# A change to a kernel

A Trainium2 kernel in Tile for eight cores. Each change is traced through the code before it is run; then its result is given, and at the end why.

## The inputs

From the reference program:

~~~python
kernel_name = 'mk_decoder_postln_d1_seqx_r8_318ab6'
~~~

The reference program's inputs, by name, type and shape, before any split over the cores:

~~~text
x: bfloat16 [16, 256, 128]
ctx_1024: bfloat16 [16, 64, 128]
L0_attn_Wq: bfloat16 [128, 128]
L0_attn_bq: bfloat16 [128]
L0_attn_Wk: bfloat16 [128, 128]
L0_attn_bk: bfloat16 [128]
L0_attn_Wv: bfloat16 [128, 128]
L0_attn_bv: bfloat16 [128]
L0_attn_Wo: bfloat16 [128, 128]
L0_attn_bo: bfloat16 [128]
L0_attn_gamma: bfloat16 [128]
L0_attn_beta: bfloat16 [128]
L0_xattn_Wq: bfloat16 [128, 1024]
L0_xattn_Wk: bfloat16 [128, 1024]
L0_xattn_Wv: bfloat16 [128, 1024]
L0_xattn_Wo: bfloat16 [1024, 128]
L0_ffn_w_gate: bfloat16 [352, 128]
L0_ffn_w_up: bfloat16 [352, 128]
L0_ffn_w_down: bfloat16 [128, 352]
~~~

## The kernel

This version passes the check below. Lines that stand in the diff are not repeated here, as marked.

~~~python
import numpy as np
import ml_dtypes
import concourse.tile as tile
from concourse import bass, mybir
F32 = mybir.dt.float32
F32R = mybir.dt.float32r
BF = mybir.dt.bfloat16
F16 = mybir.dt.float16
I32 = mybir.dt.int32
U16 = mybir.dt.uint16
AF = mybir.ActivationFunctionType
OP = mybir.AluOpType
AX = mybir.AxisListType
def input_shard_spec():
    s = (("core_a", "core_b", "hbm"), None, None)
# ... lines 16 to 30 stand in the diff
    cb_np, e_np = _consts()
    cb_d = nc.inline_tensor(cb_np)
    e_d = nc.inline_tensor(e_np)
    x, ctx = ins["x"], ins["ctx_1024"]
# ... lines 35 to 89 stand in the diff
        eps6 = sb([128, 1], F32, "eps6")
# ... lines 91 to 114 stand in the diff
        xT = [sb([128, 256], BF, f"xT{b}") for b in range(2)]
        v_s = [sb([128, 2, 128], F32R, f"v_s{b}") for b in range(2)]
        kn = [sb([128, 32, 8], F32R, f"kn{b}") for b in range(2)]
        qT = [sb([128, 256], F32R, f"qT{b}") for b in range(2)]
        xb = [sb([128, 256], F32, f"xb{b}") for b in range(2)]
        x1T = [sb([128, 256], F32R, f"x1T{b}") for b in range(2)]
# ... lines 121 to 238 stand in the diff
                src = a_p[:].rearrange("p (h b r) -> p b h r", b=2, r=64)
                dst = am[:, :, 4 * g : 4 * g + 4, :]
                if g % 2:
# ... lines 242 to 365 stand in the diff
            r3 = lambda a: a.rearrange("p (g e) -> p g e", e=16)
# ... lines 367 to 437 stand in the diff
                (recv,) = cc.sems
                cc.remote_dma_broadcast_einops(every[b][:], fin[b][:].rearrange("p t d -> p (t d)"), remote_sem=recv, repeat="R p f -> S p R f")
                cc.wait_inc(recv, 16, acquire=[every[b][:]])
            nc.sync.dma_start(
                out=outs[0].rearrange("(r b) (p i) d -> b p r (i d)", b=2, i=2)[b],
                in_=every[b][:],
            )
~~~

## The check

Each version is built for the chip and then run in the instruction-level simulator with its race detector on. The run must end, and the outputs must be finite and agree with the reference within bounds. A version can fail by a data race, a semaphore race, a deadlock, NaN or inf, wrong values, a read of memory that it has not written, or a refusal by the build. The simulator fills memory that was never written with NaN and refuses most reads of bytes that still belong to an earlier tile. Tile gives a tile its slot at its first write; tiles of one tag take their slots in the order in which the code first writes them, while other ready work may be reordered; a deadlock over slots is found when the kernel is built.

## Change 1, to the kernel above

~~~diff
--- before.py
+++ after.py
@@ -16,15 +16,24 @@
     return {"x": s, "ctx_1024": s}
 def _consts():
     eye = np.eye(128, dtype=np.float32)
-    b = np.zeros((128, 386), np.float32)
+    b = np.zeros((128, 416), np.float32)
     b[:, 0:128] = eye
     b[:, 128:256] = eye - 1.0 / 128.0
     b[:, 256:384] = np.kron(np.eye(16), np.ones((8, 8)))
-    b[:64, 384] = 1.0
-    b[64:, 385] = 1.0
-    e = np.kron(np.eye(16), np.ones((1, 64)))
+    for j in range(4):
+        b[:64, 384 + 10 * j] = 1.0
+        b[64:, 385 + 10 * j] = 1.0
+    e = -np.kron(np.eye(16), np.ones((1, 64)))
     return b.astype(ml_dtypes.bfloat16), e.astype(ml_dtypes.bfloat16)
 CH = ((0, 128), (128, 128), (256, 96))
+def _emit(streams):
+    live = [[t, i, g] for i, (t, g) in enumerate(streams)]
+    while live:
+        cur = min(live, key=lambda s: (s[0], s[1]))
+        try:
+            cur[0] += next(cur[2])
+        except StopIteration:
+            live.remove(cur)
 def kernel(tc: tile.TileContext, ins: dict, outs: list) -> None:
     nc = tc.nc
     V, S, G, T = nc.vector, nc.scalar, nc.gpsimd, nc.tensor
@@ -35,55 +44,54 @@
     with (
         tc.sbuf_pool(name="k", bufs=1) as kp,
         tc.sbuf_pool(name="w", bufs=2) as wp,
-        tc.tile_pool(name="pa", bufs=2, space=bass.MemoryType.PSUM) as pa,
-        tc.tile_pool(name="pm", bufs=2, space=bass.MemoryType.PSUM) as pm,
-        tc.tile_pool(name="pw", bufs=2, space=bass.MemoryType.PSUM) as pw,
+        tc.sbuf_pool(name="w4", bufs=3) as w4,
+        tc.tile_pool(name="pp", bufs=6, space=bass.MemoryType.PSUM) as pp,
+        tc.tile_pool(name="py", bufs=2, space=bass.MemoryType.PSUM) as py,
     ):
         def sb(shape, dt, name, pool=kp, **kw):
             return pool.tile(shape, dt, name=name, **kw)
         def tmp(shape, dt, name, tag):
-            return wp.tile(shape, dt, name=name, tag=tag)
-        def big(name, dt=F32, shape=(128, 1024)):
-            return pa.tile(list(shape), dt, name=name, tag="a")
-        def med(name, dt=F32, shape=(128, 512)):
-            return pm.tile(list(shape), dt, name=name, tag="m")
-        def wps(name, dt=F32, shape=(128, 512)):
-            return pw.tile(list(shape), dt, name=name, tag="w")
+            four = tag[:2] in ("hh", "en", "sg", "sl", "hq", "hT", "z2", "mv", "st", "lv") or tag == "h"
+            return (w4 if four else wp).tile(shape, dt, name=name, tag=tag)
+        def ps(name, dt=F32, shape=(128, 512)):
+            return pp.tile(list(shape), dt, name=name, tag="p")
         x_tok = [sb([128, 2, 128], BF, f"x_tok{b}") for b in range(2)]
-        cb = sb([128, 386], BF, "cb")
+        cb = sb([128, 416], BF, "cb")
         wk, wv, wq, wo = (sb([128, 128], BF, n) for n in ("wk", "wv", "wq", "wo"))
         rows = sb([4, 128], BF, "rows")
         bkv = sb([1, 256], BF, "bkv")
         ctx_t = sb([128, 128], BF, "ctx_t")
         xwq, xwk, xwv = (sb([128, 1024], BF, n) for n in ("xwq", "xwk", "xwv"))
         xwo = sb([128, 8, 128], BF, "xwo")
-        eb = sb([16, 1024], BF, "eb")
+        nege = sb([16, 1024], BF, "nege")
         wgu = sb([88, 8, 128], BF, "wgu")
         wdn = sb([128, 352], BF, "wdn")
         A_ = "L0_attn_"
         nc.sync.dma_start(x_tok[0][:], x[0].rearrange("(p i) d -> p i d", i=2))
-        nc.scalar.dma_start(cb[:], cb_d[:, :])
+        S.dma_start(cb[:], cb_d[:, :])
+        G.dma_start(bkv[:, 0:128], ins[A_ + "bk"][None, :])
         nc.sync.dma_start(wk[:], ins[A_ + "Wk"][:, :])
-        nc.scalar.dma_start(wv[:], ins[A_ + "Wv"][:, :])
-        nc.sync.dma_start(x_tok[1][:], x[1].rearrange("(p i) d -> p i d", i=2))
-        nc.scalar.dma_start(wq[:], ins[A_ + "Wq"][:, :])
+        S.dma_start(x_tok[1][:], x[1].rearrange("(p i) d -> p i d", i=2))
+        G.dma_start(bkv[:, 128:256], ins[A_ + "bv"][None, :])
+        nc.sync.dma_start(wv[:], ins[A_ + "Wv"][:, :])
+        S.dma_start(wq[:], ins[A_ + "Wq"][:, :])
         nc.sync.dma_start(ctx_t[:], ctx.rearrange("b r d -> (b r) d"))
-        nc.scalar.dma_start(wo[:], ins[A_ + "Wo"][:, :])
-        G.dma_start(bkv[:, 0:128], ins[A_ + "bk"][None, :])
-        G.dma_start(bkv[:, 128:256], ins[A_ + "bv"][None, :])
         nc.sync.dma_start(xwk[:], ins["L0_xattn_Wk"][:, :])
+        for i, n in enumerate(("bq", "bo", "gamma", "beta")):
+            G.dma_start(rows[i : i + 1, :], ins[A_ + n][None, :])
+        nc.sync.dma_start(wo[:], ins[A_ + "Wo"][:, :])
+        nc.sync.dma_start(wgu[:, 0:4, :], ins["L0_ffn_w_gate"].rearrange("(j p) k -> p j k", p=88))
         nc.sync.dma_start(xwq[:], ins["L0_xattn_Wq"][:, :])
+        nc.sync.dma_start(wgu[:, 4:8, :], ins["L0_ffn_w_up"].rearrange("(j p) k -> p j k", p=88))
         nc.sync.dma_start(xwv[:], ins["L0_xattn_Wv"][:, :])
         nc.sync.dma_start(xwo[:], ins["L0_xattn_Wo"].rearrange("(c p) f -> p c f", p=128))
-        for i, n in enumerate(("bq", "bo", "gamma", "beta")):
-            G.dma_start(rows[i : i + 1, :], ins[A_ + n][None, :])
-        G.dma_start(wgu[:, 0:4, :], ins["L0_ffn_w_gate"].rearrange("(j p) k -> p j k", p=88))
-        G.dma_start(wgu[:, 4:8, :], ins["L0_ffn_w_up"].rearrange("(j p) k -> p j k", p=88))
-        G.dma_start(wdn[:], ins["L0_ffn_w_down"][:, :])
-        nc.sync.dma_start(eb[:], e_d[:, :])
+        nc.sync.dma_start(wdn[:], ins["L0_ffn_w_down"][:, :])
+        nc.sync.dma_start(nege[:], e_d[:, :])
         S.preload_act_table_set("natural_log_exp_and_others")
         idb, cenb = cb[:, 0:128], cb[:, 128:256]
-        ones_b = sb([1, 512], BF, "ones_b")
+        junk = sb([128, 512], BF, "junk")
+        V.memset(junk[:], 0.0)
+        ones_b = sb([1, 128], BF, "ones_b")
         V.memset(ones_b[:], 1.0)
         ones_r = sb([1, 256], F32R, "ones_r")
         V.memset(ones_r[:].bitcast(F32), 1.0)
@@ -91,24 +99,25 @@
         V.memset(eps6[:], 1e-6)
         eps5 = sb([128, 1], F32, "eps5")
         V.memset(eps5[:], 1e-5)
-        nhalf = sb([128, 4], F32, "nhalf")
-        V.memset(nhalf[:], -0.5)
         avgr = sb([128, 128], F32R, "avgr")
         V.memset(avgr[:].bitcast(F32), 1.0 / 128.0)
+        kbd = sb([128, 8, 2, 128], F32R, "kbd")
+        vbd = sb([128, 8, 2, 2, 64], F32R, "vbd")
+        V.memset(kbd[0:64, :, 1, :].bitcast(F32), 0.0)
+        V.memset(kbd[64:128, :, 0, :].bitcast(F32), 0.0)
+        G.memset(vbd[0:64, :, :, 1, :].bitcast(F32), 0.0)
+        G.memset(vbd[64:128, :, :, 0, :].bitcast(F32), 0.0)
+        mask = sb([128, 128], F32, "mask")
+        G.tensor_copy(mask[:], cb[:, 256:384])
         cf = sb([128, 2, 128], F32, "cf")
         G.tensor_copy(cf[:].rearrange("p a d -> p (a d)"), cb[:, 0:256])
         idf, cenf = cf[:, 0], cf[:, 1]
         idr = cf[:, 0].bitcast(F32R)
-        mask = sb([128, 128], F32, "mask")
-        G.tensor_copy(mask[:], cb[:, 256:384])
-        esum = sb([128, 2], F16, "esum")
-        G.tensor_copy(esum[:], cb[:, 384:386])
-        kbd = sb([128, 8, 2, 128], F32R, "kbd")
-        vbd = sb([128, 8, 2, 2, 64], F32R, "vbd")
-        G.memset(kbd[0:64, :, 1, :].bitcast(F32), 0.0)
-        G.memset(kbd[64:128, :, 0, :].bitcast(F32), 0.0)
-        G.memset(vbd[0:64, :, :, 1, :].bitcast(F32), 0.0)
-        G.memset(vbd[64:128, :, :, 0, :].bitcast(F32), 0.0)
+        esum = sb([128, 4, 8], F16, "esum")
+        G.tensor_copy(esum[:].rearrange("p a d -> p (a d)"), cb[:, 384:416])
+        one1 = sb([128, 1], F32, "one1")
+        V.memset(one1[:], 1.0)
+        er = sb([8, 512], F32R, "er")
         cols = sb([128, 4], F32, "cols")
         bo_b = sb([128, 1], BF, "bo_b")
         bq, gam, bet = cols[:, 0:1], cols[:, 2:3], cols[:, 3:4]
@@ -121,118 +130,152 @@
         x1f = [sb([128, 256], F32, f"x1f{b}") for b in range(2)]
         woc = sb([128, 128], F32R, "woc")
         boc = sb([1, 128], F32R, "boc")
-        def stage_kv(b):
-            kv_p = med(f"kv_p{b}", F32, (128, 2, 256))
-            xT_p = wps(f"xT_p{b}", BF, (128, 256))
+        am = sb([128, 2, 16, 64], F32R, "am")
+        vw = sb([128, 2, 8, 128], F32R, "vw")
+        ctxT = sb([128, 128], BF, "ctxT")
+        wqT = sb([128, 8, 128], F32R, "wqT")
+        xwor = sb([128, 8, 128], F32R, "xwor")
+        wguT = sb([128, 2, 352], F32R, "wguT")
+        wdT = sb([128, 3, 128], BF, "wdT")
+        x2 = [sb([128, 2, 128], F32, f"x2{b}") for b in range(2)]
+        fin = [sb([128, 2, 128], BF, f"fin{b}") for b in range(2)]
+        done = set()
+        def need(*keys):
+            while not all(k in done for k in keys):
+                yield 100
+        def warm(t, n=1):
+            for _ in range(n):
+                T.matmul(t, lhsT=junk[:, 0:128], rhs=junk[:], start=True, stop=True)
+        def rstd_T(src, eps, nm):
+            sq = tmp([128, 256], F32R, nm + "sq", "sq")
+            S.activation(sq[:], src, AF.Square)
+            yield 500
+            vp = ps(nm + "vp", F32, (128, 256))
+            T.matmul(vp[:], lhsT=avgr[:], rhs=sq[:], start=True, stop=True)
+            ln = tmp([128, 256], F32, nm + "ln", "ln")
+            S.activation(ln[:], vp[:], AF.Ln, bias=eps)
+            rs = tmp([128, 256], F32, nm + "rs", "rs")
+            S.activation(rs[:], ln[:], AF.Exp, scale=-0.5)
+            yield 1100
+            return rs
+        def attn(b):
+            xT_p = ps(f"xT_p{b}", BF, (128, 256))
             for i in range(2):
                 T.transpose(xT_p[:, i * 128 : (i + 1) * 128], x_tok[b][:, i, :], idb)
             V.tensor_copy(xT[b][:], xT_p[:])
-            for i in range(2):
-                xt = xT[b][:, i * 128 : (i + 1) * 128]
-                T.matmul(kv_p[:, i, :], lhsT=ones_b[:, 0:128], rhs=bkv[:], start=True, stop=False)
-                T.matmul(kv_p[:, i, 0:128], lhsT=xt, rhs=wk[:], start=False, stop=False)
-                T.matmul(kv_p[:, i, 128:256], lhsT=xt, rhs=wv[:], start=False, stop=True)
+            done.add(f"xT{b}")
+            yield 700
+            k_p = ps(f"kk_p{b}", F32, (128, 2, 128))
+            for i in range(2):
+                T.matmul(k_p[:, i], lhsT=xT[b][:, i * 128 : (i + 1) * 128], rhs=wk[:], start=True, stop=False)
+                T.matmul(k_p[:, i], lhsT=ones_b[:], rhs=bkv[:, 0:128], start=False, stop=True)
             ek = tmp([128, 2, 128], F32, f"ek{b}", "ek")
-            S.activation(ek[:], kv_p[:, :, 0:128], AF.Exp)
+            S.activation(ek[:], k_p[:], AF.Exp)
             rk = tmp([128, 2, 128], F32, f"rk{b}", "rk")
-            S.activation(rk[:], kv_p[:, :, 0:128], AF.Relu)
+            S.activation(rk[:], k_p[:], AF.Relu)
+            yield 900
             f = lambda a: a[:].rearrange("p t d -> p (t d)")
             kk = tmp([128, 256], F32, f"kk{b}", "kk")
             V.scalar_tensor_tensor(out=kk[:], in0=f(ek), scalar=1.0, in1=f(rk), op0=OP.min, op1=OP.add)
             k2 = tmp([128, 256], F32, f"k2{b}", "k2")
-            V.tensor_tensor(out=k2[:], in0=kk[:], in1=kk[:], op=OP.mult)
-            S.activation(v_s[b][:], kv_p[:, :, 128:256], AF.Copy)
+            S.activation(k2[:], kk[:], AF.Square)
             kss = tmp([128, 32], F32, f"kss{b}", "kss")
             V.tensor_reduce(out=kss[:], in_=k2[:].rearrange("p (h d) -> p h d", d=8), axis=AX.X, op=OP.add)
+            v_p = ps(f"av_p{b}", F32, (128, 2, 128))
+            for i in range(2):
+                T.matmul(v_p[:, i], lhsT=xT[b][:, i * 128 : (i + 1) * 128], rhs=wv[:], start=True, stop=False)
+                T.matmul(v_p[:, i], lhsT=ones_b[:], rhs=bkv[:, 128:256], start=False, stop=True)
+            S.activation(v_s[b][:], v_p[:], AF.Copy)
+            yield 1200
             kln = tmp([128, 32], F32, f"kln{b}", "kln")
             S.activation(kln[:], kss[:], AF.Ln, bias=eps6[:])
             krn = tmp([128, 32], F32, f"krn{b}", "krn")
             S.activation(krn[:], kln[:], AF.Exp, scale=-0.5)
             V.tensor_tensor(out=kn[b][:], in0=kk[:].rearrange("p (h d) -> p h d", d=8), in1=krn[:].unsqueeze(2).broadcast_to([128, 32, 8]), op=OP.mult)
-        def stage_cols():
-            cols_p = wps("cols_p", BF, (128, 4))
-            T.transpose(cols_p[:], rows[:], idb[0:4, 0:4])
-            V.tensor_copy(cols[:], cols_p[:])
-            V.tensor_copy(bo_b[:], cols_p[:, 1:2])
-        def stage_q(b):
-            q_p = wps(f"q_p{b}", F32, (128, 256))
-            T.matmul(q_p[:], lhsT=wq[:], rhs=xT[b][:], start=True, stop=True)
-            eq = tmp([128, 256], F32, f"eq{b}", "eq")
-            S.activation(eq[:], q_p[:], AF.Exp, bias=bq)
-            rq = tmp([128, 256], F32, f"rq{b}", "rq")
-            S.activation(rq[:], q_p[:], AF.Relu, bias=bq)
-            V.scalar_tensor_tensor(out=qT[b][:], in0=eq[:], scalar=1.0, in1=rq[:], op0=OP.min, op1=OP.add)
-            G.tensor_scalar(out=xb[b][:], in0=xT[b][:], scalar1=bet, scalar2=0.0, op0=OP.add, op1=OP.add)
-        def stage_wo():
-            woT_p = wps("woT_p", BF, (128, 128))
-            T.transpose(woT_p[:], wo[:], idb)
-            woT = sb([128, 128], BF, "woT")
-            S.activation(woT[:], woT_p[:], AF.Copy)
-            woc_p = wps("woc_p", F32, (128, 128))
-            T.matmul(woc_p[:], lhsT=woT[:], rhs=cenb, start=True, stop=True)
-            S.activation(woc[:], woc_p[:], AF.Copy)
-            boc_p = wps("boc_p", F32, (1, 128))
-            T.matmul(boc_p[:], lhsT=bo_b[:], rhs=cenb, start=True, stop=True)
-            S.activation(boc[:], boc_p[:], AF.Copy)
-        def rstd_T(src, eps, nm):
-            sq = tmp([128, 256], F32R, nm + "sq", "sq")
-            S.activation(sq[:], src, AF.Square)
-            vp = med(nm + "vp", F32, (128, 256))
-            T.matmul(vp[:], lhsT=avgr[:], rhs=sq[:], start=True, stop=True)
-            ln = tmp([128, 256], F32, nm + "ln", "ln")
-            S.activation(ln[:], vp[:], AF.Ln, bias=eps)
-            rs = tmp([128, 256], F32, nm + "rs", "rs")
-            S.activation(rs[:], ln[:], AF.Exp, scale=-0.5)
-            return rs
-        def stage_ln1(b):
-            kvt_p = med(f"kvt_p{b}", F32, (128, 128))
+            yield 1100
+            kvt_p = ps(f"kvt_p{b}", F32, (128, 128))
             for i in range(2):
                 T.matmul(kvt_p[:], lhsT=v_s[b][:, i, :], rhs=kn[b][:, 16 * i : 16 * i + 16, :].rearrange("p h d -> p (h d)"), start=(i == 0), stop=(i == 1))
             kvt = tmp([128, 128], F32R, f"kvt{b}", "kvt")
             V.tensor_tensor(out=kvt[:], in0=kvt_p[:], in1=mask[:], op=OP.mult)
-            kvo_p = med(f"kvo_p{b}", F32, (128, 128))
+            yield 700
+            yield from need("wo")
+            kvo_p = ps(f"kvo_p{b}", F32, (128, 128))
             T.matmul(kvo_p[:], lhsT=kvt[:], rhs=woc[:], start=True, stop=True)
             kvo = tmp([128, 128], F32R, f"kvo{b}", "kvo")
             V.tensor_copy(kvo[:], kvo_p[:])
-            y_p = big(f"y_p{b}", F32, (128, 256))
+            yield 600
+            yield from need(f"q{b}", "wo")
+            y_p = ps(f"y_p{b}", F32, (128, 256))
             T.matmul(y_p[:], lhsT=cenb, rhs=xT[b][:], start=True, stop=False)
             T.matmul(y_p[:], lhsT=boc[:], rhs=ones_r[:], start=False, stop=False)
             T.matmul(y_p[:], lhsT=kvo[:], rhs=qT[b][:], start=False, stop=True)
-            rs = rstd_T(y_p[:], eps6[:], f"l0{b}")
+            rs = yield from rstd_T(y_p[:], eps6[:], f"l0{b}")
             a = tmp([128, 256], F32, f"a{b}", "a")
             V.tensor_tensor(out=a[:], in0=y_p[:], in1=rs[:], op=OP.mult)
             z = tmp([128, 256], F32, f"z{b}", "z")
             V.scalar_tensor_tensor(out=z[:], in0=a[:], scalar=gam, in1=xb[b][:], op0=OP.mult, op1=OP.add)
-            z_p = big(f"z_p{b}", F32, (128, 256))
+            yield 1000
+            z_p = ps(f"z_p{b}", F32, (128, 256))
             T.matmul(z_p[:], lhsT=cenf, rhs=z[:], start=True, stop=True)
-            rs = rstd_T(z_p[:], eps5[:], f"l1{b}")
+            rs = yield from rstd_T(z_p[:], eps5[:], f"l1{b}")
             V.tensor_tensor(out=x1T[b][:], in0=z_p[:], in1=rs[:], op=OP.mult)
             V.tensor_tensor(out=x1f[b][:], in0=z_p[:], in1=rs[:], op=OP.mult)
-        am = sb([128, 2, 16, 64], F32R, "am")
-        vw = sb([128, 2, 8, 128], F32R, "vw")
-        ctxT = sb([128, 128], BF, "ctxT")
-        wqT = sb([128, 8, 128], F32R, "wqT")
-        xwor = sb([128, 8, 128], F32R, "xwor")
-        er = sb([16, 1024], F32R, "er")
-        nege = sb([16, 1024], BF, "nege")
+            yield 600
+        def prep_a():
+            cols_p = ps("cols_p", BF, (128, 4))
+            T.transpose(cols_p[:], rows[:], idb[0:4, 0:4])
+            S.activation(cols[:], cols_p[:], AF.Copy)
+            S.activation(bo_b[:], cols_p[:, 1:2], AF.Copy)
+            yield 500
+            for b in range(2):
+                yield from need(f"xT{b}")
+                q_p = ps(f"q_p{b}", F32, (128, 256))
+                T.matmul(q_p[:], lhsT=wq[:], rhs=xT[b][:], start=True, stop=True)
+                eq = tmp([128, 256], F32, f"eq{b}", "eq")
+                S.activation(eq[:], q_p[:], AF.Exp, bias=bq)
+                rq = tmp([128, 256], F32, f"rq{b}", "rq")
+                S.activation(rq[:], q_p[:], AF.Relu, bias=bq)
+                yield 900
+                V.scalar_tensor_tensor(out=qT[b][:], in0=eq[:], scalar=1.0, in1=rq[:], op0=OP.min, op1=OP.add)
+                V.tensor_scalar(out=xb[b][:], in0=xT[b][:], scalar1=bet, scalar2=None, op0=OP.add)
+                done.add(f"q{b}")
+                if b == 0:
+                    woT_p = ps("woT_p", BF, (128, 128))
+                    T.transpose(woT_p[:], wo[:], idb)
+                    woT = sb([128, 128], BF, "woT")
+                    S.activation(woT[:], woT_p[:], AF.Copy)
+                    yield 400
+                    woc_p = ps("woc_p", F32, (128, 128))
+                    T.matmul(woc_p[:], lhsT=woT[:], rhs=cenb, start=True, stop=True)
+                    S.activation(woc[:], woc_p[:], AF.Copy)
+                    boc_p = ps("boc_p", F32, (1, 128))
+                    T.matmul(boc_p[:], lhsT=bo_b[:], rhs=cenb, start=True, stop=True)
+                    S.activation(boc[:], boc_p[:], AF.Copy)
+                    done.add("wo")
+                    yield 400
         def prep_k():
-            ctxT_p = wps("ctxT_p", BF, (128, 128))
+            ctxT_p = ps("ctxT_p", BF, (128, 128))
             T.transpose(ctxT_p[:], ctx_t[:], idb)
             S.activation(ctxT[:], ctxT_p[:], AF.Copy)
+            yield 600
             for g in range(2):
-                k_p = wps(f"k_p{g}", F32, (128, 4, 128))
+                k_p = ps(f"k_p{g}", F32, (128, 4, 128))
                 for i in range(4):
                     c = 4 * g + i
                     T.matmul(k_p[:, i, :], lhsT=xwk[:, c * 128 : (c + 1) * 128], rhs=ctxT[:], start=True, stop=True)
                 S.activation(kbd[0:64, 4 * g : 4 * g + 4, 0, :], k_p[0:64], AF.Copy, scale=0.125)
-                V.tensor_scalar(out=kbd[64:128, 4 * g : 4 * g + 4, 1, :], in0=k_p[64:128], scalar1=0.125, scalar2=None, op0=OP.mult)
-            wqT_p = wps("wqT_p", BF, (128, 8, 128))
-            for c in range(8):
-                T.transpose(wqT_p[:, c, :], xwq[:, c * 128 : (c + 1) * 128], idb)
-            S.activation(wqT[:, 0:4], wqT_p[:, 0:4], AF.Copy)
-            V.tensor_copy(wqT[:, 4:8], wqT_p[:, 4:8])
+                S.activation(kbd[64:128, 4 * g : 4 * g + 4, 1, :], k_p[64:128], AF.Copy, scale=0.125)
+                yield 1000
+            for g in range(2):
+                wqT_p = ps(f"wqT_p{g}", BF, (128, 4, 128))
+                for i in range(4):
+                    c = 4 * g + i
+                    T.transpose(wqT_p[:, i, :], xwq[:, c * 128 : (c + 1) * 128], idb)
+                S.activation(wqT[:, 4 * g : 4 * g + 4], wqT_p[:], AF.Copy)
+                yield 600
             for g in range(4):
-                a_p = wps(f"a_p{g}", F32, (128, 512))
+                a_p = ps(f"a_p{g}", F32, (128, 512))
                 for i in range(2):
                     c = 2 * g + i
                     T.matmul(a_p[:, i * 256 : (i + 1) * 256], lhsT=wqT[:, c, :], rhs=kbd[:, c, :, :].rearrange("p h r -> p (h r)"), start=True, stop=True)
@@ -242,124 +285,164 @@
                     V.tensor_copy(dst, src)
                 else:
                     S.activation(dst, src, AF.Copy)
-            G.tensor_copy(er[:], eb[:])
-            G.tensor_scalar(out=nege[:], in0=eb[:], scalar1=-1.0, scalar2=0.0, op0=OP.mult, op1=OP.add)
+                yield 550
+            done.add("am")
         def prep_v():
+            G.tensor_scalar(out=er[:], in0=nege[0:8, 0:512], scalar1=-1.0, scalar2=0.0, op0=OP.mult, op1=OP.add)
+            yield from need("am")
             G.tensor_copy(xwor[:], xwo[:])
             for g in range(2):
-                v_p = wps(f"v_p{g}", F32, (128, 4, 128))
+                v_p = ps(f"v_p{g}", F32, (128, 4, 128))
                 for i in range(4):
                     c = 4 * g + i
                     T.matmul(v_p[:, i, :], lhsT=xwv[:, c * 128 : (c + 1) * 128], rhs=ctxT[:], start=True, stop=True)
                 S.activation(vbd[0:64, 4 * g : 4 * g + 4, :, 0, :], v_p[0:64].rearrange("p c (b r) -> p c b r", b=2), AF.Copy)
-                V.tensor_copy(vbd[64:128, 4 * g : 4 * g + 4, :, 1, :], v_p[64:128].rearrange("p c (b r) -> p c b r", b=2))
+                S.activation(vbd[64:128, 4 * g : 4 * g + 4, :, 1, :], v_p[64:128].rearrange("p c (b r) -> p c b r", b=2), AF.Copy)
+                yield 1000
             for b in range(2):
                 for g in range(2):
-                    vw_p = wps(f"vw_p{b}{g}", F32, (128, 4, 128))
+                    vw_p = ps(f"vw_p{b}{g}", F32, (128, 4, 128))
                     for i in range(4):
                         c = 4 * g + i
                         T.matmul(vw_p[:, i, :], lhsT=vbd[:, c, b].rearrange("p h r -> p (h r)"), rhs=xwor[:, c, :], start=True, stop=True)
-                    if g:
-                        V.tensor_copy(vw[:, b, 4 * g : 4 * g + 4], vw_p[:])
-                    else:
-                        S.activation(vw[:, b, 4 * g : 4 * g + 4], vw_p[:], AF.Copy)
-        wguT = sb([128, 2, 352], F32R, "wguT")
-        wdT = sb([128, 3, 128], BF, "wdT")
+                    S.activation(vw[:, b, 4 * g : 4 * g + 4], vw_p[:], AF.Copy)
+                    done.add(f"vw{b}{g}")
+                    yield 600
         def quant_w(w, P, n, nm, outt):
             nb = n // 16
             am_ = sb([P, nb], F32, nm + "am")
             V.tensor_reduce(out=am_[:], in_=w.rearrange("p (g e) -> p g e", e=16), axis=AX.X, op=OP.max, apply_absolute_value=True)
+            yield 600
             bs = sb([P, nb], F32, nm + "bs")
             V.tensor_scalar(out=bs[:], in0=am_[:], scalar1=1.0 / 6.0, scalar2=1e-12, op0=OP.mult, op1=OP.max)
             iv = sb([P, nb], F32, nm + "iv")
             V.reciprocal(out=iv[:], in_=bs[:])
-            V.tensor_scalar(out=iv[:], in0=iv[:], scalar1=1.0 - 2.0**-22, scalar2=None, op0=OP.mult)
-            v = sb([P, n], F32, nm + "v")
+            G.tensor_scalar(out=iv[:], in0=iv[:], scalar1=1.0 - 2.0**-22, scalar2=0.0, op0=OP.mult, op1=OP.add)
+            yield 600
+            v = tmp([P, n], F32, nm + "v", "qv")
             bc = lambda a: a[:].unsqueeze(2).broadcast_to([P, nb, 16])
             r3 = lambda a: a.rearrange("p (g e) -> p g e", e=16)
             G.tensor_tensor(out=r3(v[:]), in0=r3(w), in1=bc(iv), op=OP.mult)
-            c = sb([P, n], F32, nm + "c")
+            yield 1200
+            c = tmp([P, n], F32, nm + "c", "qc")
             V.tensor_scalar(out=c[:].bitcast(I32), in0=v[:].bitcast(I32), scalar1=0x7F800000, scalar2=None, op0=OP.bitwise_and)
             V.tensor_scalar(out=c[:], in0=c[:], scalar1=1.0, scalar2=1.5 * 2.0**22, op0=OP.max, op1=OP.mult)
+            yield 900
             G.tensor_tensor(out=v[:], in0=v[:], in1=c[:], op=OP.add)
             G.tensor_tensor(out=v[:], in0=v[:], in1=c[:], op=OP.subtract)
             G.tensor_tensor(out=r3(outt), in0=r3(v[:]), in1=bc(bs), op=OP.mult)
-        def prep_ffn():
+            yield 3800
+        def prep_gu():
             wguq = sb([88, 8, 128], F32R, "wguq")
             for g in range(2):
                 f = lambda a: a[:, 4 * g : 4 * g + 4, :].rearrange("p j k -> p (j k)")
-                quant_w(f(wgu), 88, 512, f"qg{g}", f(wguq))
-                wp_ = wps(f"wg_p{g}", F32R, (128, 352))
+                yield from quant_w(f(wgu), 88, 512, f"qg{g}", f(wguq))
+                wp_ = ps(f"wg_p{g}", F32R, (128, 352))
                 for j in range(4):
                     T.transpose(wp_[:, j * 88 : (j + 1) * 88], wguq[:, 4 * g + j, :], idr[0:88, 0:88])
                 S.activation(wguT[:, g, :], wp_[:].bitcast(F32), AF.Copy)
+                done.add(f"gu{g}")
+        def prep_d():
             wdq = sb([128, 352], BF, "wdq")
-            quant_w(wdn[:], 128, 352, "qd", wdq[:])
-            wd_p = wps("wd_p", BF, (128, 3, 128))
+            yield from quant_w(wdn[:], 128, 352, "qd", wdq[:])
+            wd_p = ps("wd_p", BF, (128, 3, 128))
             for i, (o, n) in enumerate(CH):
                 T.transpose(wd_p[0:n, i, :], wdq[:, o : o + n], idb)
             S.activation(wdT[:, 0:2], wd_p[:, 0:2], AF.Copy)
             S.activation(wdT[0:96, 2], wd_p[0:96, 2], AF.Copy)
-        PN = [sb([128, 8, 256], F32R, f"PN{b}") for b in range(2)]
-        x2 = [sb([128, 2, 128], F32, f"x2{b}") for b in range(2)]
-        fin = [sb([128, 2, 128], BF, f"fin{b}") for b in range(2)]
-        def stage_sm(b):
+            done.add("wd")
+        def xattn(b):
+            yield from need("am")
             amb = am[:, b].rearrange("p h r -> p (h r)")
             mx = tmp([128, 2, 16], BF, f"mx{b}", "mx")
             mxT = tmp([16, 256], BF, f"mxT{b}", "mxT")
             for i in range(2):
-                s_p = big(f"s_p{b}{i}")
                 for hf in range(2):
-                    T.matmul(s_p[:, hf * 512 : (hf + 1) * 512], lhsT=x1T[b][:, i * 128 : (i + 1) * 128], rhs=amb[:, hf * 512 : (hf + 1) * 512], start=True, stop=True)
-                V.tensor_reduce(out=mx[:, i, :], in_=s_p[:].rearrange("p (h r) -> p h r", r=64), axis=AX.X, op=OP.max)
-            mxT_p = med(f"mxT_p{b}", BF, (16, 256))
+                    s_p = ps(f"s_p{b}{i}{hf}")
+                    T.matmul(s_p[:], lhsT=x1T[b][:, i * 128 : (i + 1) * 128], rhs=amb[:, hf * 512 : (hf + 1) * 512], start=True, stop=True)
+                    V.tensor_reduce(out=mx[:, i, hf * 8 : hf * 8 + 8], in_=s_p[:].rearrange("p (h r) -> p h r", r=64), axis=AX.X, op=OP.max)
+                    yield 700
+            mxT_p = ps(f"mxT_p{b}", BF, (16, 256))
             for i in range(2):
                 T.transpose(mxT_p[:, i * 128 : (i + 1) * 128], mx[:, i, :], idb)
             S.activation(mxT[:], mxT_p[:], AF.Copy)
+            yield 500
+            y2_p = [py.tile([128, 128], F32, name=f"y2_p{b}{i}", tag="y") for i in range(2)]
             PT = tmp([128, 8, 256], F16, f"PT{b}", "PT")
-            sm_p = med(f"sm_p{b}", F32, (128, 2, 16))
-            for g in range(2):
-                st_p = big(f"st_p{b}{g}", F32, (128, 4, 256))
-                for i in range(4):
-                    c = 4 * g + i
+            PN = tmp([128, 8, 256], F32R, f"PN{b}", "PN")
+            for i in range(2):
+                T.matmul(y2_p[i][:], lhsT=x1f[b][:, i * 128 : (i + 1) * 128], rhs=idf, start=True, stop=False)
+            def score(g):
+                st_p = ps(f"st_p{b}{g}", F32, (128, 2, 256))
+                for i in range(2):
+                    c = 2 * g + i
                     T.matmul(st_p[:, i, :], lhsT=amb[:, c * 128 : (c + 1) * 128], rhs=x1T[b][:], start=True, stop=False)
                     T.matmul(st_p[:, i, :], lhsT=nege[:, c * 128 : (c + 1) * 128], rhs=mxT[:], start=False, stop=True)
-                S.activation(PT[:, 4 * g : 4 * g + 4, :], st_p[:], AF.Exp)
+                S.activation(PT[:, 2 * g : 2 * g + 2, :], st_p[:], AF.Exp)
+            def sums(hf):
+                sm_p = ps(f"sm_p{b}{hf}", F32, (8, 256))
+                for j in range(4):
+                    T.matmul(sm_p[:], lhsT=esum[:, j], rhs=PT[:, 4 * hf + j, :], start=(j == 0), stop=(j == 3))
+                ls = tmp([8, 256], F32, f"ls{b}{hf}", "ls")
+                S.activation(ls[:], sm_p[:], AF.Ln)
+                rT = tmp([8, 256], F32R, f"rT{b}{hf}", "rT")
+                S.activation(rT[:], ls[:], AF.Exp, scale=-1.0)
+                return rT
+            def norm(g, rT):
+                r_p = ps(f"r_p{b}{g}", F32, (128, 2, 256))
                 for i in range(2):
-                    for c in range(4 * g, 4 * g + 4):
-                        T.matmul(sm_p[:, i, 2 * c : 2 * c + 2], lhsT=PT[:, c, i * 128 : (i + 1) * 128], rhs=esum[:], start=True, stop=True)
-            ri = tmp([128, 2, 16], F32, f"ri{b}", "ri")
-            V.reciprocal(out=ri[:], in_=sm_p[:])
-            riT_p = med(f"riT_p{b}", F32, (16, 256))
-            for i in range(2):
-                T.transpose(riT_p[:, i * 128 : (i + 1) * 128], ri[:, i, :], idf)
-            riT = tmp([16, 256], F32R, f"riT{b}", "riT")
-            S.activation(riT[:], riT_p[:], AF.Copy)
-            for g in range(2):
-                r_p = big(f"r_p{b}{g}", F32, (128, 4, 256))
-                for i in range(4):
-                    c = 4 * g + i
-                    T.matmul(r_p[:, i, :], lhsT=er[:, c * 128 : (c + 1) * 128], rhs=riT[:], start=True, stop=True)
-                V.tensor_tensor(out=PN[b][:, 4 * g : 4 * g + 4, :], in0=r_p[:], in1=PT[:, 4 * g : 4 * g + 4, :], op=OP.mult)
-        def ln_tok(src, out, i, tag):
-            mv = tmp([128, 2], F32, f"mv{tag}", "mv")
-            st = tmp([128, 6], F32, f"st{tag}", "st")
-            V.bn_stats(out=st[:], in_=src)
-            V.bn_aggr(out=mv[:], in_=st[:])
-            ve = tmp([128, 1], F32, f"ve{tag}", "ve")
-            V.tensor_scalar(out=ve[:], in0=mv[:, 1:2], scalar1=1e-5, scalar2=None, op0=OP.add)
-            rs = tmp([128, 1], F32, f"rs{tag}", "rstok")
-            G.tensor_tensor(out=rs[:], in0=ve[:], in1=nhalf[:, 0:1], op=OP.pow)
-            V.tensor_scalar(out=out, in0=src, scalar1=mv[:, 0:1], scalar2=rs[:], op0=OP.subtract, op1=OP.mult)
-        def stage_pv(b):
-            y2_p = med(f"y2_p{b}", F32, (128, 2, 128))
-            for i in range(2):
-                tok = slice(i * 128, (i + 1) * 128)
-                T.matmul(y2_p[:, i, :], lhsT=x1f[b][:, tok], rhs=idf, start=True, stop=False)
-                for c in range(8):
-                    T.matmul(y2_p[:, i, :], lhsT=PN[b][:, c, tok], rhs=vw[:, b, c, :], start=False, stop=(c == 7))
-            for i in range(2):
-                ln_tok(y2_p[:, i, :], x2[b][:, i, :], i, f"A{b}{i}")
+                    c = (2 * g + i) % 4
+                    T.matmul(r_p[:, i, :], lhsT=er[:, c * 128 : (c + 1) * 128], rhs=rT[:], start=True, stop=True)
+                V.tensor_tensor(out=PN[:, 2 * g : 2 * g + 2, :], in0=PT[:, 2 * g : 2 * g + 2, :], in1=r_p[:], op=OP.mult)
+            def pv(g):
+                for i in range(2):
+                    for c in (2 * g, 2 * g + 1):
+                        T.matmul(y2_p[i][:], lhsT=PN[:, c, i * 128 : (i + 1) * 128], rhs=vw[:, b, c, :], start=False, stop=(c == 7))
+            score(0)
+            yield 600
+            score(1)
+            yield 800
+            r0 = sums(0)
+            yield 300
+            score(2)
+            yield 700
+            norm(0, r0)
+            yield 300
+            score(3)
+            yield 400
+            norm(1, r0)
+            yield 300
+            r1 = sums(1)
+            yield 200
+            yield from need(f"vw{b}0", f"vw{b}1")
+            pv(0)
+            yield 400
+            pv(1)
+            yield 400
+            norm(2, r1)
+            yield 600
+            norm(3, r1)
+            yield 100
+            pv(2)
+            yield 600
+            pv(3)
+            yield 400
+            yield from ln_tok([y2_p[i][:] for i in range(2)], [x2[b][:, i, :] for i in range(2)], f"A{b}")
+        def ln_tok(src, out, tag):
+            n = len(src)
+            mv = tmp([128, n, 2], F32, f"mv{tag}", "mv")
+            for i in range(n):
+                st = tmp([128, 6], F32, f"st{tag}{i}", "st")
+                V.bn_stats(out=st[:], in_=src[i])
+                V.bn_aggr(out=mv[:, i, :], in_=st[:])
+            yield 500
+            lv = tmp([128, n], F32, f"lv{tag}", "lv")
+            S.activation(lv[:], mv[:, :, 1], AF.Ln, bias=eps5[:])
+            rs = tmp([128, n], F32, f"rs{tag}", "rstok")
+            S.activation(rs[:], lv[:], AF.Exp, scale=-0.5)
+            yield 600
+            for i in range(n):
+                V.tensor_scalar(out=out[i], in0=src[i], scalar1=mv[:, i, 0:1], scalar2=rs[:, i : i + 1], op0=OP.subtract, op1=OP.mult)
         def quant(src, n, nm_, tg, vdt, outt, eng):
             nb = n // 16
             t_ = lambda shape, dt, s: tmp(shape, dt, nm_ + s, tg + s)
@@ -367,71 +450,103 @@
             bc = lambda a: a[:].unsqueeze(2).broadcast_to([128, nb, 16])
             am_ = t_([128, nb], F32, "am")
             V.tensor_reduce(out=am_[:], in_=r3(src), axis=AX.X, op=OP.max, apply_absolute_value=True)
+            yield 550
             bsc = t_([128, nb], F32, "bs")
             V.tensor_scalar(out=bsc[:], in0=am_[:], scalar1=1.0 / 6.0, scalar2=1e-12, op0=OP.mult, op1=OP.max)
+            yield 200
             iv = t_([128, nb], F32, "iv")
             V.reciprocal(out=iv[:], in_=bsc[:])
+            yield 300
             v_ = t_([128, n], vdt, "v")
             V.tensor_tensor(out=r3(v_[:]), in0=r3(src), in1=bc(iv), op=OP.mult)
+            yield 500
             e_ = t_([128, n], vdt, "e")
             idt, em = (I32, 0x7F800000) if vdt == F32 else (U16, 0x7C00)
             V.tensor_scalar(out=e_[:].bitcast(idt), in0=v_[:].bitcast(idt), scalar1=em, scalar2=None, op0=OP.bitwise_and)
+            yield 300
             c_ = t_([128, n], F16, "c")
             V.tensor_scalar(out=c_[:], in0=e_[:], scalar1=1.0, scalar2=768.0, op0=OP.max, op1=OP.mult)
+            yield 300
             r_ = t_([128, n], F16, "t")
             V.tensor_tensor(out=r_[:], in0=v_[:], in1=c_[:], op=OP.add)
+            yield 400
             q_ = t_([128, n], F16, "q")
             V.tensor_tensor(out=q_[:], in0=r_[:], in1=c_[:], op=OP.subtract)
+            yield 350
             eng.tensor_tensor(out=r3(outt), in0=r3(q_[:]), in1=bc(bsc), op=OP.mult)
-        def stage_ffn(b):
+        def ffn_x(b, xqT):
             xq = tmp([128, 2, 128], F32R, f"xq{b}", "xq")
-            quant(x2[b][:].rearrange("p i d -> p (i d)"), 256, f"xx{b}", "xx", F32, xq[:].rearrange("p i d -> p (i d)"), V)
-            xqT_p = med(f"xqT_p{b}", F32R, (128, 256))
+            yield from quant(x2[b][:].rearrange("p i d -> p (i d)"), 256, f"xx{b}", "xx", F32, xq[:].rearrange("p i d -> p (i d)"), V)
+            yield 450
+            xqT_p = ps(f"xqT_p{b}", F32R, (128, 256))
             for i in range(2):
                 T.transpose(xqT_p[:, i * 128 : (i + 1) * 128], xq[:, i, :], idr)
+            S.activation(xqT[:], xqT_p[:].bitcast(F32), AF.Copy)
+            yield 700
+        def ffn_h(b, i, xqT):
+            yield from need("gu0", "gu1")
+            gp, up = (ps(f"{n}{b}{i}", F32, (128, 352)) for n in ("g_p", "u_p"))
+            for g, p_ in enumerate((gp, up)):
+                T.matmul(p_[:], lhsT=xqT[:, i * 128 : (i + 1) * 128], rhs=wguT[:, g, :], start=True, stop=True)
+            en = tmp([128, 352], F32, f"en{b}{i}", "en")
+            S.activation(en[:], gp[:], AF.Exp, scale=-1.0)
+            yield 900
+            lg = tmp([128, 352], F32, f"lg{b}{i}", "lg")
+            S.activation(lg[:], en[:], AF.Ln, bias=one1[:])
+            sg = tmp([128, 352], F32, f"sg{b}{i}", "sg")
+            S.activation(sg[:], lg[:], AF.Exp, scale=-1.0)
+            yield 1000
+            sl = tmp([128, 352], F32, f"sl{b}{i}", "sl")
+            V.tensor_tensor(out=sl[:], in0=gp[:], in1=sg[:], op=OP.mult)
+            yield 550
+            h = tmp([128, 352], F32, f"h{b}{i}", "h")
+            V.tensor_tensor(out=h[:], in0=up[:], in1=sl[:], op=OP.mult)
+            yield 550
+            hq = tmp([128, 352], BF, f"hq{b}{i}", "hq")
+            yield from quant(h[:], 352, f"hh{b}{i}", "hh", F16, hq[:], G)
+            yield 800
+            hT_p = ps(f"hT_p{b}{i}", BF, (128, 3, 128))
+            for j, (o, n) in enumerate(CH):
+                T.transpose(hT_p[0:n, j, :], hq[:, o : o + n], idb)
+            hT = tmp([128, 3, 128], BF, f"hT{b}{i}", "hT")
+            S.activation(hT[:, 0:2], hT_p[:, 0:2], AF.Copy)
+            S.activation(hT[0:96, 2], hT_p[0:96, 2], AF.Copy)
+            yield 700
+            yield from need("wd")
+            o_p = ps(f"o_p{b}{i}", F32, (128, 128))
+            for j, (o, n) in enumerate(CH):
+                T.matmul(o_p[:], lhsT=hT[0:n, j, :], rhs=wdT[0:n, j, :], start=(j == 0), stop=(j == 2))
+            z2 = tmp([128, 128], F32, f"z2{b}{i}", "z2")
+            V.tensor_tensor(out=z2[:], in0=o_p[:], in1=x2[b][:, i, :], op=OP.add)
+            yield 500
+            yield from ln_tok([z2[:]], [fin[b][:, i, :]], f"B{b}{i}")
+        def par(*gens):
+            live = [[t, k, g] for k, (t, g) in enumerate(gens)]
+            now = 0
+            while live:
+                cur = min(live, key=lambda s: (s[0], s[1]))
+                if cur[0] > now:
+                    yield cur[0] - now
+                    now = cur[0]
+                try:
+                    cur[0] += next(cur[2])
+                except StopIteration:
+                    live.remove(cur)
+        def batch(b):
+            yield from attn(b)
+            yield from xattn(b)
             xqT = tmp([128, 256], F32R, f"xqT{b}", "xqT")
-            S.activation(xqT[:], xqT_p[:].bitcast(F32), AF.Copy)
-            for i in range(2):
-                gp, up = (wps(f"{n}{b}{i}", F32, (128, 352)) for n in ("g_p", "u_p"))
-                for g, p_ in enumerate((gp, up)):
-                    T.matmul(p_[:], lhsT=xqT[:, i * 128 : (i + 1) * 128], rhs=wguT[:, g, :], start=True, stop=True)
-                th = tmp([128, 352], F32, f"th{b}{i}", "th")
-                S.activation(th[:], gp[:], AF.Tanh, scale=0.5)
-                sl = tmp([128, 352], F32, f"sl{b}{i}", "sl")
-                V.scalar_tensor_tensor(out=sl[:], in0=th[:], scalar=1.0, in1=gp[:], op0=OP.add, op1=OP.mult)
-                h = tmp([128, 352], F32, f"h{b}{i}", "h")
-                V.scalar_tensor_tensor(out=h[:], in0=sl[:], scalar=0.5, in1=up[:], op0=OP.mult, op1=OP.mult)
-                hq = tmp([128, 352], BF, f"hq{b}{i}", "hq")
-                quant(h[:], 352, f"hh{b}{i}", "hh", F16, hq[:], G)
-                hT_p = med(f"hT_p{b}{i}", BF, (128, 3, 128))
-                for j, (o, n) in enumerate(CH):
-                    T.transpose(hT_p[0:n, j, :], hq[:, o : o + n], idb)
-                hT = tmp([128, 3, 128], BF, f"hT{b}{i}", "hT")
-                S.activation(hT[:, 0:2], hT_p[:, 0:2], AF.Copy)
-                S.activation(hT[0:96, 2], hT_p[0:96, 2], AF.Copy)
-                o_p = med(f"o_p{b}{i}", F32, (128, 128))
-                for j, (o, n) in enumerate(CH):
-                    T.matmul(o_p[:], lhsT=hT[0:n, j, :], rhs=wdT[0:n, j, :], start=(j == 0), stop=(j == 2))
-                z2 = tmp([128, 128], F32, f"z2{b}{i}", "z2")
-                V.tensor_tensor(out=z2[:], in0=o_p[:], in1=x2[b][:, i, :], op=OP.add)
-                ln_tok(z2[:], fin[b][:, i, :], i, f"B{b}{i}")
-        stage_kv(0)
-        stage_cols()
-        stage_q(0)
-        stage_kv(1)
-        stage_q(1)
-        stage_wo()
-        stage_ln1(0)
-        prep_k()
-        stage_ln1(1)
-        prep_v()
-        stage_sm(0)
-        prep_ffn()
-        stage_pv(0)
-        stage_sm(1)
-        stage_ffn(0)
-        stage_pv(1)
-        stage_ffn(1)
+            yield from ffn_x(b, xqT)
+            yield from par((0, ffn_h(b, 0, xqT)), (500, ffn_h(b, 1, xqT)))
+        _emit([
+            (0, batch(0)),
+            (2000, prep_a()),
+            (4500, batch(1)),
+            (3500, prep_k()),
+            (12500, prep_v()),
+            (7000, prep_gu()),
+            (9000, prep_d()),
+        ])
         every = [sb([128, 8, 256], BF, f"every{b}") for b in range(2)]
         for b in range(2):
             with tc.collective(replica_groups=[list(range(8))], shared_outs=[every[b][:]], sems=1) as cc:
~~~

### Trace

1. Hunks in order.
 - `_consts`: `cb` grows to 416 columns; `e` is negated. `_emit` interleaves generators by a nominal clock.
 - Pools: `pp` (6 bufs, tag "p"), `py` (2 bufs, tag "y"), `w4` (3 bufs).
 - Loads reordered; `eb` becomes `nege`; `junk`, `one1`, `er` [8,512], `esum` [128,4,8] added; `nhalf` gone.
 - Stages become generators with `need`/`done`. K and V get separate PSUM tiles.
 - Softmax: sums come out transposed, with the reciprocal by Ln/Exp. Layer-norm rstd by Ln/Exp, sigmoid by Exp/Ln/Exp. `quant_w` temporaries use tags "qv", "qc".

2. Constants. `384 + 10*j`, j=0..3, gives 384, 394, 404, 414, and the partner column ends at 415, inside 416. As `[128,4,8]`, offset 10j is row j, column 2j, and 10j+1 is column 2j+1. So `lhsT=esum[:, j]` is [128,8] and puts the two head sums of chunk 4hf+j in rows 2j and 2j+1. Four matmuls with `start=(j == 0)`, `stop=(j == 3)` fill all 8 rows; rows of other heads receive zeros.

3. `er`. `nege[0:8, 0:512]` times -1.0 is the one-hot expansion for heads 0..7. `norm` takes `c = (2 * g + i) % 4`: g=0 gives 0,1; g=1 gives 2,3; g=2 gives 0,1 with `r1`; g=3 gives 2,3. Rows of `rT` match chunk pairs in each half. K=8 on both operands, both F32R and both written as F32R by G and S. Indexing agrees.

4. PSUM size. Largest "p" shapes: (128,512) F32, (128,4,128) F32, (128,2,256) F32, all 2048 bytes, one bank. 6 + 2 = 8 banks, exactly the memory. Every matmul output stays in one bank.

5. Accumulation groups. In `k_p` i=0 runs start then bias, and only then does i=1 start; the start clears bits over the bank, not data, as the Trainium skill's PSUM page states, and i=0 is complete by then. Could i=1 start be pulled between, if `bkv` arrives late? Two TensorE accesses of one tile's bank keep queue order, so no. `st_p` closes likewise. Each `y2_p[i]` stays open across other work but owns its bank, so no other group clears its bits.

6. Emission clock, to see whether names are written before they are read. `batch(0)`: x transpose 0, K 700, V 1600, `kvt` 3900, `kvo` 4600, `y_p` 5200, `z_p` 7800, `x1T` 9400, `xattn` 10000. `prep_a`: `cols` 2000, q0 2500, woT 3400, "wo" 3800; for b=1 it polls until 4600, since at 4500 index 1 goes ahead of index 2; "q1" at 5500. `prep_k`: "am" added at 9500, before 10000. `prep_v`: `er` 12500, last `vw` 16300; `pv(0)` at 16900. `norm(0)` reads `er` at 15700. `prep_gu`: gu0 14100, gu1 21200; `prep_d`: "wd" 16100; `ffn_h` begins at 24550. `batch(1)` runs 4500 later throughout and never stalls. All reads follow writes in code, so Tile orders them; even the waits are guarded by `need`.

7. Does a "p" slot cycle exist? A cycle needs a tile whose last reader depends on a "p" tile six or more places later. `y_p0` (5200) is read last by `a` at 6800, which needs `vp` at 5700; between them comes only `kk_p1` at 5200. `z_p0` (7800) needs `vp` at 8300; between them come a_p1 at 7850 and attn(1)'s small tiles. Batch 1: `y_p1` 9700 to `vp` 10200, with only `s_p` at 10000 between. `z_p1` 12300 to 12800 sees `v_p0` at 12500 and little else. All other tiles are drained by SBUF work.

8. Are gate tiles able to exhaust the six? b0 holds `gp`, `up` for i=0 from 24550 and i=1 from 25050, four slots, released at 27000 and 27500. b1's four begin at 29050 and end at 31500 and 32000. b0's `hT_p` comes at 31250 and 31750. Readers of gate tiles need only `en`, `lg`, `sg`, `sl`, `h`. `lg` has 2 bufs and its reader `sg` needs a slot of 3 released by `sl`, which needs no later `lg`. No cycle there.

9. Tag "y": `y2_p` of b1 is first written at 17800, while b0's pair is released only at 20500 in code. Does b0 depend on anything behind b1's tile? Its `norm(3)` and `pv` need `r_p` slots. b1's `s_p`, `st_p` and `r_p` drain without y; only the `x1f` matmuls, `pv` (from 21400) and `ln_tok` of b1 need it. The tile waits, other ready work proceeds, and `ln_tok` of b0 frees it.

10. `rT`, `ls` with 2 bufs. Order is b0r0, b0r1 (16700), b1r0 (19200), b1r1 (21200). b1r0 waits on norm(1) of b0 at 16400; b1r1 waits on norm(3) of b0 at 18300. Both lie earlier in code. `PT` and `PN` need two slots for two batches. "qv"/"qc": order g0, d, g1 in both tags, consistent.

11. Operands. `PN` has `PT` in SBUF and `r_p` in PSUM; `sl` and `h` have one PSUM input each, within VectorE's limit of one. G touches only SBUF. `kbd[64:128]` comes from `k_p[64:128]` by ScalarE on matching partitions. `lv` reads `mv[:, :, 1]`, [128,n], after both `bn_aggr`. `wd_p[0:96, 2]` is written before being read.

12. Values. Softmax sums are near or above 1, since the row max is subtracted, so Ln is defined. `exp(-ln(1+exp(-g)))` equals the sigmoid that tanh gave, and 0.5 has left `h` correctly. Var plus eps5 stays positive. Small Ln/Exp errors before the 4-bit rounding may flip a few codes; the old rstd and tanh paths had similar rounding exposure.

13. SBUF. The large new pool is w4, near 11 KiB times 3, and most of its tags stood in `w` before; the rest offsets removals such as per-name quant temporaries. The total, about 207.5 KiB, is close to the limit of about 208 KiB, but under it. `junk` is written and never read, which harms nothing.

14. Weighing: no certain fault appears. The riskiest access is b1's `y2_p` first write while b0's banks are live, closed by `ln_tok([y2_p[i][:] ...` of b0 not depending on any tile behind it. The residual risk is a slot cycle missed or rounding flips. The forecast is a pass.

Verdict before the run: it passes the check (chance of passing: 83 in 100).

### Result

The version passed the check.

## Why change 1 passed

A near version read memory that it had not written, or went out of bounds:

~~~text
concourse.bass_interp.WorkerFailure: Worker process crashed during simulation: 1 (exit code 1), 2 (exit code 1), 3 (exit code 1), 4 (exit code 1), 5 (exit code 1), 6 (exit code 1), 7 (exit code 1), 8 (exit code 1)
Worker 1 raised RuntimeError: Attempt to read data for sbuf tensor xT1_178 (id: 37) accessed memory that's uninitialized
(The other workers' errors are in this exception's `raised`, and on stderr.)
~~~

From that version to this one (the hunks that bear on the fault; 17 others are left out):

~~~diff
--- before.py
+++ after.py
@@ -135,4 +140,8 @@
         x2 = [sb([128, 2, 128], F32, f"x2{b}") for b in range(2)]
         fin = [sb([128, 2, 128], BF, f"fin{b}") for b in range(2)]
+        done = set()
+        def need(*keys):
+            while not all(k in done for k in keys):
+                yield 100
         def warm(t, n=1):
             for _ in range(n):
@@ -155,4 +164,5 @@
                 T.transpose(xT_p[:, i * 128 : (i + 1) * 128], x_tok[b][:, i, :], idb)
             V.tensor_copy(xT[b][:], xT_p[:])
+            done.add(f"xT{b}")
             yield 700
             k_p = ps(f"kk_p{b}", F32, (128, 2, 128))
@@ -218,4 +230,5 @@
             yield 500
             for b in range(2):
+                yield from need(f"xT{b}")
                 q_p = ps(f"q_p{b}", F32, (128, 256))
                 T.matmul(q_p[:], lhsT=wq[:], rhs=xT[b][:], start=True, stop=True)
~~~

The place where this version could most easily break is the reading of `xT[1]` in `prep_a`, which is a separate stream from the `batch(1)` that writes it. Tile derives dependencies from the order in which code emits instructions, so a read emitted before its write has nothing to wait for.

`_emit` picks the lowest nominal time. `prep_a` starts at 2000 and advances 500, 900, 400, 400, so it reaches b=1 at 4200. `batch(1)` starts at 4500, where `attn(1)` first writes `xT[1]`.

The near version has no check there. Its stream times are not printed; with those above it emits `T.matmul(q_p[:], lhsT=wq[:], rhs=xT[b][:], ...)` for b=1 ahead of the write, and the message names `xT1_178` as uninitialized. The message names no reading instruction; that matmul is likely the one.

Here `yield from need(f"xT{b}")` polls at 4200 to 4500. At 4500 `prep_a` (index 1) still goes first and polls again. `batch(1)` then emits the copy and `done.add(f"xT{b}")`, and at 4600 the matmul is emitted, now a true read after write. The rule deciding it follows from the code and the simulator's message: emission order must put the write first.

On a chip. No chip run of this version is shown, and a pass in the simulator leaves that open.

The trace in hindsight. The forecast was right. Step 6 decided it: it ran the nominal clock of each stream and found that `prep_a` for b=1 "polls until 4600", with `batch(1)` emitting its write at 4500. That is exactly the hole of the near version.

One claim in step 7 is false: between `z_p0` and its `vp` it puts "a_p1 at 7850 and attn(1)'s small tiles". `attn(1)` takes no PSUM tile between 7800 and 8300; `kvt_p1` comes at 8400. The conclusion is unaffected. Step 1 also lists `er` and `esum` as added, but both stood in the version before and were only reshaped, from [16, 1024] and [128, 2].

The pass settles the doubts about a slot cycle in tags "p" and "y", and about rounding flips for this test's inputs.

To carry over. When a kernel's stages become generators interleaved by a nominal clock, run that clock for every tile shared between streams and check that the write is emitted before the read, ties included. Tile cannot order a read that the code emits first.
